# A change to a kernel

A Trainium2 kernel in Tile. Each change is traced through the code before it is run; then its result is given, and at the end why.

## The inputs

The reference program's inputs, by name, type and shape:

~~~text
x: float32 [6250, 128]
src: int32 [100000]
dst: int32 [100000]
edge_attr_16: float32 [100000, 16]
edge_type_8: int32 [100000]
edge_weight1: float32 [100000, 1]
L0_gnn_W_l: float32 [128, 128]
L0_gnn_b_l: float32 [128]
L0_gnn_W_r: float32 [128, 128]
L1_gnn_weight: float32 [8, 128, 128]
L1_gnn_bias: float32 [128]
L2_gnn_W: float32 [5, 256, 256]
L2_gnn_w_ih: float32 [768, 256]
L2_gnn_w_hh: float32 [768, 256]
L2_gnn_b_ih: float32 [768]
L2_gnn_b_hh: float32 [768]
L2_gnn_l0_w: float32 [256, 384]
L2_gnn_l0_b: float32 [256]
L2_gnn_l1_w: float32 [128, 256]
L2_gnn_l1_b: float32 [128]
L3_gnn_eW1: float32 [272, 128]
L3_gnn_eb1: float32 [128]
L3_gnn_eW2: float32 [128, 128]
L3_gnn_eb2: float32 [128]
L3_gnn_nW1: float32 [256, 128]
L3_gnn_nb1: float32 [128]
L3_gnn_nW2: float32 [128, 128]
L3_gnn_nb2: float32 [128]
~~~

## The kernel

This version passes the check below. Parts that the changes do not touch are left out, as marked.

~~~python
from contextlib import ExitStack
import concourse.bass as bass
import concourse.tile as tile
from concourse import mybir
from concourse.masks import make_identity
from concourse._compat import with_exitstack
F32 = mybir.dt.float32
BF16 = mybir.dt.bfloat16
I32 = mybir.dt.int32
AF = mybir.ActivationFunctionType
ALU = mybir.AluOpType
AX = mybir.AxisListType
P = 128
N, E, D = 6250, 100000, 128
NT = (N + P - 1) // P
NPAD = NT * P
EP, EC = 125, E // 125
EH = EC // 2
G = 2
GS = G * P
NG = E // GS + NT
W = NG * G
# ... lines 23 to 28 left out
RCH = 40
U = 12
US = 256
SU = 11
DW = 512
SLOTS = 18
NU = (N + U - 1) // U
NUR = 528
KH = (NT + 1) // 2
SLACK = 768
NK = (E + P - 1) // P
NKP = 7 * P
WB = 56
# ... lines 42 to 51 left out
def place(tc, sort, rows, ps, ident, ones, key_i, keep, last_i, k):
    nc = tc.nc
    jp = sort.tile([P, P], F32, name=f"jp{k}")
    nc.gpsimd.iota(jp, pattern=[[1, P]], base=0, channel_multiplier=-1, allow_small_or_imprecise_dtypes=True)
    before = sort.tile([P, P], F32, name=f"before{k}")
    nc.vector.tensor_scalar(before, jp, 0.0, None, op0=ALU.is_gt)
# ... lines 58 to 63 left out
    nc.gpsimd.iota(iota_g, pattern=[[1, NG]], base=0, channel_multiplier=0, allow_small_or_imprecise_dtypes=True)
    iota_p = sort.tile([P, 1], F32, name=f"iota_p{k}")
    nc.gpsimd.iota(iota_p, pattern=[[0, 1]], base=0, channel_multiplier=1, allow_small_or_imprecise_dtypes=True)
    def one_of(b, name):
        oh = sort.tile([EP, EC], BF16, tag="oh", bufs=3, name=name)
        nc.vector.tensor_scalar(oh, binf, float(b), None, op0=ALU.is_equal)
# ... lines 70 to 97 left out
    base = sort.tile([NT, 1], F32, tag="base", name=f"base{k}")
    nc.vector.tensor_copy(base, p_b[:NT, :1])
    base_s = sort.tile([NT, 1], F32, tag="base_s", name=f"base_s{k}")
    nc.vector.tensor_scalar(base_s, base, float(GS), None, op0=ALU.mult)
    pre = sort.tile([NT, EC], F32, tag="pre", name=f"pre{k}")
    nc.vector.scalar_tensor_tensor(pre, cur, base_s, cnt, op0=ALU.add, op1=ALU.subtract)
    first = sort.tile([NT, NG], F32, tag="first", name=f"first{k}")
    nc.vector.tensor_scalar(first, iota_g, base, None, op0=ALU.is_equal)
# ... lines 106 to 114 left out
    l0 = sort.tile([P, NT], F32, tag="l0", name=f"l0{k}")
    nc.vector.tensor_scalar(l0, p_l[:, :NT], 1.0, float(P), op0=ALU.subtract, op1=ALU.mult)
    nc.vector.tensor_scalar(last_i, l0, iota_p, None, op0=ALU.add)
# ... lines 118 to 137 left out
    nc.vector.scalar_tensor_tensor(row, p_i, float(W), t_i, op0=ALU.mult, op1=ALU.add)
    return row
@with_exitstack
def general(ctx: ExitStack, tc: tile.TileContext, a, out):
# ... lines 142 to 144 left out
    dram = ctx.enter_context(tc.tile_pool(name="dram", bufs=1, space=bass.MemoryType.DRAM))
# ... lines 146 to 150 left out
    nc.gpsimd.iota(iota_n, pattern=[[1, P]], base=0, channel_multiplier=0,
                   allow_small_or_imprecise_dtypes=True)
    iota_p = const.tile([P, 1], F32, name="iota_p")
    nc.gpsimd.iota(iota_p, pattern=[[0, 1]], base=0, channel_multiplier=1,
                   allow_small_or_imprecise_dtypes=True)
# ... lines 156 to 164 left out
    with tc.tile_pool(name="sort", bufs=1) as sort:
# ... lines 166 to 176 left out
        FB = 110
# ... lines 178 to 180 left out
        for w0 in range(0, W, FB):
            w1 = min(w0 + FB, W)
# ... lines 183 to 187 left out
        def scatter(rec, j, table, row, c, group):
            st = nc.gpsimd.indirect_dma_start(
                out=table, out_offset=bass.IndirectOffsetOnAxis(ap=row[:, c:c + 1], axis=0),
                in_=rec[:, j, :], in_offset=None)
            tc.declare_no_dep(st.ins, group=group, reason="rows of other edges")
            tc.add_to_no_dep_group(group, st.ins)
# ... lines 194 to 202 left out
        CB = 50
        attr = a["edge_attr_16"].rearrange("(p c) k -> p c k", p=EP)
        for c0 in range(0, EC, CB):
            at = sort.tile([EP, CB, 16], F32, tag="at", bufs=2, name=f"at{c0}")
# ... lines 207 to 304 left out
    with tc.tile_pool(name="l0", bufs=1) as l0:
# ... lines 306 to 351 left out
    with tc.tile_pool(name="l1", bufs=1) as l1:
# ... lines 353 to 380 left out
    with tc.tile_pool(name="l2", bufs=1) as l2:
# ... lines 382 to 393 left out
        w0 = load_w(l2, "l0_wT", 3, 256)
        b0 = load_c(l2, "l0_b", 2)
        w1 = load_w(l2, "l1_wT", 2, D)
        b1 = row_of("L2_gnn_l1_b", D)
        hT = l2.tile([P, 2, NPAD], F32, name="hT")
        wT_v = a["WT"].rearrange("l (k p) n -> l p k n", p=P)
        for layer in range(LAYERS):
            wT = l2.tile([P, 2, 256], F32, tag="wT", name=f"wT{layer}")
            nc.sync.dma_start(wT, wT_v[layer])
            wf = l2.tile([P, 2, 6 * D], F32, tag="wf", bufs=2, name=f"wf{layer}")
# ... lines 404 to 415 left out
            for t0, t1 in chunks:
                n = (t1 - t0) * P
                cs = slice(t0 * P, t1 * P)
                nm = f"{layer}_{t0}"
# ... lines 420 to 424 left out
                aT = l2.tile([P, 2, 512], F32, tag="aT", bufs=2, name=f"aT{nm}")
# ... lines 426 to 430 left out
                hold = [xT[:, cs]] if layer == 0 else [hT[:, 0, cs], hT[:, 1, cs]]
                new = []
# ... lines 433 to 481 left out
            y0 = l2.tile([P, 2, 512], F32, tag="aT", bufs=2, name=f"y0_{t0}")
# ... lines 483 to 498 left out
    with tc.tile_pool(name="l3", bufs=1) as l3:
# ... lines 500 to 522 left out
        for c0 in range(0, NG, RCH):
            c1 = min(c0 + RCH, NG)
# ... lines 525 to 530 left out
            for g in range(c0, c1):
# ... lines 532 to 534 left out
                aT = l3.tile([G * R2, P], F32, tag="aT3", bufs=3, name=f"aT3_{g}")
# ... lines 536 to 557 left out
        for t0, t1 in chunks:
# ... lines 559 to 564 left out
            aT = l3.tile([P, 512], F32, tag="aTn", bufs=2, name=f"aTn{t0}")
            nc.vector.tensor_copy(aT[:, :n], p[:, :n])
            p = ps(f"u_p{t0}")
            nc.tensor.matmul(p[:, :n], n1[:, 0, :], xT[:, t0 * P:t1 * P], start=True, stop=False)
            nc.tensor.matmul(p[:, :n], n1[:, 1, :], aT[:, :n], start=False, stop=True)
# ... lines 570 to 585 left out
def even(ctx: ExitStack, tc: tile.TileContext, a, out, rec_d, start_d, list_d, rc):
    nc = tc.nc
    const = ctx.enter_context(tc.tile_pool(name="fconst", bufs=1))
    dram = ctx.enter_context(tc.tile_pool(name="fdram", bufs=1, space=bass.MemoryType.DRAM))
# ... lines 590 to 593 left out
    nc.gpsimd.iota(iota_n, pattern=[[1, P]], base=0, channel_multiplier=0,
# ... lines 595 to 597 left out
    rec3_d = dram.tile([P * W3 + P * NK - E, R3], F32, name="rec3_d")
# ... lines 599 to 603 left out
    x1_d = dram.tile([NPAD, D], F32, name="x1_d")
    x2_d = dram.tile([NPAD, D], F32, name="x2_d")
    xT_d = dram.tile([P, NPAD], F32, name="xT_d")
    tab = [dram.tile([NPAD, 2 * D], F32, name="tab0")]
# ... lines 608 to 615 stand in the diff
    listed = [t for ts in sparse for t in ts]
    src_l = const.tile([P, len(listed), SLOTS], I32, name="src_l")
    loc_l = const.tile([P, len(listed), SLOTS], F32, name="loc_l")
    hots = [(i, j) for i in range(len(listed)) for j in range(SLOTS)]
    def split(pool, parts, v, shape, name, tag="rest"):
# ... lines 621 to 623 left out
        nc.scalar.copy(hi, v)
        nc.vector.tensor_tensor(r, v, hi, op=ALU.subtract)
        nc.scalar.copy(mid, r)
        nc.vector.tensor_tensor(lo, r, mid, op=ALU.subtract)
    def halve(parts, v):
        hi, lo = parts
        nc.scalar.copy(hi, v)
        nc.vector.tensor_tensor(lo, v, hi.bitcast(F32), op=ALU.subtract)
    def play(*events):
        for _, f in sorted((e for es in events for e in es), key=lambda e: e[0]):
# ... lines 634 to 654 left out
    def gather(dst, table, idx):
        nc.gpsimd.indirect_dma_start(out=dst, out_offset=None, in_=table,
                                     in_offset=bass.IndirectOffsetOnAxis(ap=idx, axis=0))
    def layer_norm(ys, dsts, nm):
# ... lines 659 to 664 left out
        v = work.tile([P, LNB], F32, tag="var", name=f"fvar{nm}")
        nc.vector.tensor_scalar(v[:, :m], mv[:, :m, 1], EPS, None, op0=ALU.add)
        r = work.tile([P, LNB], F32, tag="sq", name=f"fsd{nm}")
        nc.scalar.activation(r[:, :m], v[:, :m], AF.Sqrt)
        rs = work.tile([P, LNB], F32, tag="rs", name=f"frs{nm}")
        nc.vector.reciprocal(rs[:, :m], r[:, :m])
        for j, (y, d) in enumerate(zip(ys, dsts)):
# ... lines 672 to 675 left out
    with tc.tile_pool(name="f0", bufs=1) as l0, \
            tc.tile_pool(name="f0p", bufs=1, space=bass.MemoryType.PSUM) as psum:
# ... lines 678 to 691 left out
        for t0, t1 in chunks:
            xin = l0.tile([P, 4, D], F32, tag="xr", bufs=3, name=f"xin{t0}")
# ... lines 694 to 702 left out
        dst_l = l0.tile([P, len(listed), SLOTS], I32, name="dst_l")
        for i, ts in enumerate(sparse):
            _, at = nc.values_load_multi_w_load_instructions(
                start[0:1, NUR + 4 * i:NUR + 4 * i + len(ts)], engines=[ET.SP], min_val=0, max_val=E,
# ... lines 707 to 718 stand in the diff
        nc.gpsimd.iota(iota_k, pattern=[[1, KH * 2 * U]], base=0, channel_multiplier=0,
                       allow_small_or_imprecise_dtypes=True)
# ... lines 721 to 728 stand in the diff
                return
            d, b, n = blocks[i]
            recs[b] = rec = l0.tile([P, SU, 2, 2], F32, tag="recs", bufs=4, name=f"recs{b}")
            _, at = nc.values_load_multi_w_load_instructions(
                start[0:1, b:b + n], engines=[ET.SP], min_val=0, max_val=E,
                skip_runtime_bounds_check_because="counts of edges, none above their number")
            for u in range(n):
                nc.sync.dma_start(rec[:, u, :, :].rearrange("p j r -> p (j r)"),
                                  rec_d[bass.ds(at[u], US), :].rearrange("(p j) r -> p (j r)", p=P))
        def block_keys(i):
            if i >= len(blocks):
                return
            d, b, n = blocks[i]
            rec = recs.pop(b)
            keys[b] = key = l0.tile([P, SU, 2], F32, tag="key", bufs=3, name=f"key{b}")
            nc.vector.scalar_tensor_tensor(key[:, :n, :], rec[:, :n, :, 0], float(-1024 * b),
                                           iota_u[:, :n].unsqueeze(2).to_broadcast([P, n, 2]),
                                           op0=ALU.add, op1=ALU.subtract)
            ohss[b] = ohs = l0.tile([P, 2 * SU, P], BF16, tag="ohs", bufs=2, name=f"ohs{b}")
# ... lines 748 to 750 left out
        def hot_keys(b, u):
            ks = []
            for j in range(2):
                ohk = l0.tile([P, 2 * KH * U], BF16, tag="ohk", bufs=6, name=f"ohk{b}_{u}_{j}")
                nc.vector.tensor_scalar(ohk, iota_k, keys[b][:, u, j:j + 1], None, op0=ALU.is_equal)
                ks.append(ohk)
            hot[b, u] = ks
        def subtile(d, b, u, after):
            if after:
                hot_keys(*after)
# ... lines 761 to 775 stand in the diff
            if d >= len(dense):
                return
            parts[d, g] = xs = l0.tile([P, XG, 3, D], BF16, tag="xs", bufs=3, name=f"xs{d}_{g}")
            nc.sync.dma_start(xs.rearrange("p n q d -> p n (q d)"),
                              x_in[XG * g * P:XG * (g + 1) * P, :].rearrange("(n p) d -> p n d", p=P))
        def dense0(d, s):
# ... lines 782 to 784 left out
            for q in range(3):
                nc.tensor.matmul(sums["d", d], parts[d, g][:, s % XG, q, :], stages[d][:, s, :],
# ... lines 787 to 790 left out
            if s == NT - 1:
                aggT[dense[d]] = aT = l0.tile([P, DW], F32, tag="aT0", bufs=2, name=f"aT0_{d}")
                nc.scalar.copy(aT, sums.pop(("d", d)))
                del stages[d]
        def fetch0(k):
            if k >= len(hots):
                return
            i, j = hots[k]
            msgs[k] = msg = l0.tile([P, 3 * D], BF16, tag="msg", bufs=14, name=f"m0_{k}")
            gather(msg, x_in, src_l[:, i, j:j + 1])
        def hot0(k):
            if k >= len(hots):
                return
            i, j = hots[k]
            hot[k] = s = l0.tile([P, P], BF16, tag="S", bufs=8, name=f"s0_{k}")
            nc.vector.tensor_scalar(s, iota_h, loc_l[:, i, j:j + 1], None, op0=ALU.is_equal)
        def sparse0(k):
            i, j = hots[k]
# ... lines 809 to 813 left out
            nc.tensor.matmul(p[:, :3 * D], hot.pop(k), msgs.pop(k), start=(j == 0), stop=(j == SLOTS - 1))
            if j == SLOTS - 1:
                sums["t", listed[i]] = ag = l0.tile([P, D], F32, tag="ag0", bufs=4, name=f"ag0_{i}")
                nc.vector.tensor_reduce(ag, p[:, :3 * D].rearrange("p (q d) -> p d q", q=3), AX.X, ALU.add)
                del sums["s", i]
# ... lines 819 to 825 stand in the diff
            nc.scalar.copy(aggT[ts][:, j * P:(j + 1) * P], p[:, :P])
        def post(ts, at, by):
            m, n, r0 = len(ts), len(ts) * P, ts[0] * P
            h = {}
            ev = []
            def rows(d, w=D):
                return d[r0:r0 + n, :].rearrange("(n p) d -> p n d", p=P)
            def load():
                h["xr"] = xr = l0.tile([P, 4, D], F32, tag="xr", bufs=3, name=f"xr{r0}")
# ... lines 835 to 840 stand in the diff
                p = ps(f"{name}_p{r0}")
                for j in range(m):
                    nc.tensor.transpose(p[:, j * P:(j + 1) * P], h[key][:, j, :], ident)
                h[name] = xT = l0.tile([P, DW], F32, tag=name, bufs=2, name=f"{name}{r0}")
                nc.scalar.copy(xT[:, :n], p[:, :n])
            def out1():
                aT = aggT.pop(ts)
                p = ps(f"ol_p{r0}")
                for j in range(m):
                    nc.tensor.matmul(p[:, j * D:(j + 1) * D], aT[:, j * P:(j + 1) * P], w_l[:, 0, :], start=True, stop=True)
                h["o"] = o = l0.tile([P, 4, D], F32, tag="o", bufs=2, name=f"fo{r0}")
                for j in range(m):
                    nc.vector.scalar_tensor_tensor(o[:, j, :], p[:, j * D:(j + 1) * D], rc[:, ts[j]:ts[j] + 1], b_l,
                                                   op0=ALU.mult, op1=ALU.add)
            def out2():
                o = h["o"]
                p = ps(f"or_p{r0}")
# ... lines 858 to 861 left out
                sq = l0.tile([P, 4, D], F32, tag="x0", bufs=2, name=f"fsq{r0}")
                nc.scalar.activation(sq[:, :m, :], o[:, :m, :], AF.Square)
                h["x"] = sq
            def norm():
                sq = h["x"]
                ss = l0.tile([P, 4], F32, tag="ss", bufs=2, name=f"fss{r0}")
                nc.vector.tensor_reduce(ss[:, :m], sq[:, :m, :], AX.X, ALU.add)
                nc.vector.tensor_scalar(ss[:, :m], ss[:, :m], 1e-24, None, op0=ALU.max)
                nrm = l0.tile([P, 4], F32, tag="nrm", bufs=2, name=f"fnrm{r0}")
                nc.scalar.activation(nrm[:, :m], ss[:, :m], AF.Sqrt)
                h["nrm"] = nrm
            def normed():
                o = h["o"]
                rn = l0.tile([P, 4], F32, tag="rn", bufs=2, name=f"frn{r0}")
                nc.vector.reciprocal(rn[:, :m], h["nrm"][:, :m])
                for j in range(m):
                    nc.vector.scalar_tensor_tensor(o[:, j, :], o[:, j, :], rn[:, j:j + 1], h["xr"][:, j, :],
                                                   op0=ALU.mult, op1=ALU.add)
                x = h["x"]
                layer_norm([o[:, j, :] for j in range(m)], [x[:, j, :] for j in range(m)], f"a{r0}")
                nc.sync.dma_start(rows(x1_d), x[:, :m, :])
            def product(j, i):
                ht = l0.tile([P, 512], F32, tag="ht", bufs=3, name=f"fht{r0}_{j}_{i}")
                p = ps(f"fhw_p{r0}_{j}_{i}")
                nc.tensor.matmul(p, h["xT1"][:, j * P:(j + 1) * P], wr_f[:, i * 512:(i + 1) * 512], start=True, stop=True)
                nc.scalar.copy(ht, p)
                t = ts[j]
                nc.sync.dma_start(hw_v[t * P:(t + 1) * P, 4 * i:4 * i + 4], ht.rearrange("p (r d) -> p r d", d=D))
            seq = [load, lambda: turn("xr", "xT0"), out1, out2, norm, normed, None, None, lambda: turn("x", "xT1"), None]
            for j in range(m):
                for i in range(2):
                    seq.append(lambda j=j, i=i: product(j, i))
            for k, f in enumerate(seq):
                if f:
                    ev.append((at + (by - at) * k / len(seq), f))
            return ev
        with tc.manual_schedule(engines=FOUR):
# ... lines 899 to 906 left out
            order = [(d, b, u) for d, b, n in blocks for u in range(n)]
            hot_keys(*order[0][1:])
            events = []
            for g in range(3):
                events.append((0.8, lambda g=g: parts_load(0, g)))
            for d in range(len(dense)):
                mine = [o for o in order if o[0] == d]
                for k, (_, b, u) in enumerate(mine):
# ... lines 915 to 917 left out
                    i = [x[1] for x in blocks].index(b)
                    if u == 0 and i:
                        events.append((t - 1e-6, lambda i=i: block_load(i + 1)))
                    if u == 7 and i:
                        events.append((t - 2e-6, lambda i=i: block_keys(i + 1)))
                    events.append((t, lambda d=d, b=b, u=u, nxt=nxt: subtile(d, b, u, nxt)))
# ... lines 924 to 942 stand in the diff
    with ExitStack() as ctx1:
        l1 = ctx1.enter_context(tc.tile_pool(name="f1", bufs=1))
        psum = ctx1.enter_context(tc.tile_pool(name="f1p", bufs=1, space=bass.MemoryType.PSUM))
# ... lines 946 to 952 left out
        lt = l1t.enter_context(tc.tile_pool(name="f1t", bufs=1))
        whole = E // P
        q = whole // P
        def raw(name, dtype, pad, s):
# ... lines 957 to 960 left out
            nc.sync.dma_start(t[whole - q * P:NK - q * P, q, :E - whole * P],
                              s[whole * P:E].rearrange("(o p) -> o p", o=1))
# ... lines 963 to 977 left out
        nc.vector.scalar_tensor_tensor(f_r, typ_r, float(NPAD), src_r, op0=ALU.mult, op1=ALU.add)
# ... lines 979 to 983 left out
        base = lt.tile([P, NKP], F32, name="base")
        nc.gpsimd.iota(base, pattern=[[8, NKP]], base=-WB, channel_multiplier=0, allow_small_or_imprecise_dtypes=True)
# ... lines 986 to 992 left out
        def layer1(c, p):
# ... lines 994 to 998 left out
            aT = l1.tile([P, 512], F32, tag="aT1", bufs=2, name=f"aT1_{c}")
# ... lines 1000 to 1017 left out
        def fused():
            for layer in range(LAYERS):
                wT = l1.tile([P, 2, 256], F32, tag="wT", name=f"f_wT{layer}")
                nc.sync.dma_start(wT, wT_v[:, layer])
                wf = l1.tile([P, 2, 6 * D], F32, tag="wf", name=f"f_wf{layer}")
# ... lines 1023 to 1035 left out
        def by_edge(t, v, c0, c1, w=1):
# ... lines 1037 to 1039 left out
            o, c1 = (P - 1) * NK, min(c1, E - (P - 1) * NK)
# ... lines 1041 to 1055 left out
        nc.gpsimd.iota(odd_i, pattern=[[0, 1]], base=0, channel_multiplier=1)
# ... lines 1057 to 1066 left out
        CA = 32
        def products():
            for c in range(0, NK, 8):
                if c % CA == 0:
                    n = min(CA, NK - c)
                    raw_at = sort.tile([P, CA, 16], F32, tag="at", name=f"f_at{c}")
# ... lines 1073 to 1075 left out
                    at = sort.tile([P, CA, 4, 16], F32R, tag="at4", bufs=2, name=f"f_at4_{c}")
# ... lines 1077 to 1085 left out
                aT = sort.tile([P, 512], F32R, tag="aT3", bufs=2, name=f"aT3_{c}")
# ... lines 1087 to 1103 left out
        for k in range(NK):
# ... lines 1105 to 1114 left out
            w0 = 8 * k - WB
            lo, hi = max(w0, 0), min(w0 + P, NPAD)
            for c in range(lo // 512, (hi - 1) // 512 + 1):
                c0, c1 = chunks[c][0] * P, chunks[c][1] * P
                if c not in sums:
                    sums[c] = ps(f"sum1_{c}", "sum", 3)
                    nc.tensor.matmul(sums[c][:, :c1 - c0], ident, zero[:, :c1 - c0], start=True, stop=False)
                x0, x1 = max(lo, c0), min(hi, c1)
                nc.tensor.matmul(sums[c][:, x0 - c0:x1 - c0], msg, s[:, x0 - w0:x1 - w0],
# ... lines 1124 to 1126 left out
        for _ in placed:
            pass
        for _ in made:
            pass
        for _ in fusing:
            pass
    with tc.tile_pool(name="f2", bufs=1) as l2, \
            tc.tile_pool(name="f2p", bufs=1, space=bass.MemoryType.PSUM) as psum:
# ... lines 1135 to 1137 left out
        bih = load_c(l2, "b_ih", 6)
        bhh = load_c(l2, "b_hh", 6)
        brz = l2.tile([P, 4], F32, name="f_brz")
        nc.vector.tensor_add(brz, bih[:, :4], bhh[:, :4])
# ... lines 1142 to 1155 stand in the diff
            abs_[layer, d, g] = ab = l2.tile([P, SG, DW], BF16, tag="ab", bufs=6, name=f"ab{layer}_{d}_{g}")
# ... lines 1157 to 1163 stand in the diff
            afs[layer, d, g] = af = l2.tile([P, SG, DW], F32R, tag="af", bufs=3, name=f"af{layer}_{d}_{g}")
            nc.scalar.copy(af[:, :m, :], abs_.pop((layer, d, g))[:, :m, :])
        def hs_load(layer, g):
            s0, s1 = 7 * g, 7 * g + 7
            rows = tab[table(layer)][s0 * P:s1 * P, :].rearrange("(n p) d -> p n d", p=P)
            if layer == 0:
                for q in range(2):
                    nc.sync.dma_start(hs[:, s0:s1, q, 0, :].bitcast(F32), rows[:, :, q * D:(q + 1) * D])
            else:
                nc.sync.dma_start(hs[:, s0:s1].rearrange("p n q k d -> p n (q k d)").bitcast(F32), rows)
# ... lines 1174 to 1180 stand in the diff
            if s == 0:
                for k in ks:
                    sums[layer, d, k] = ps(f"ag_p{layer}_{d}_{k}", "ag", 2)
            g = s // SG
# ... lines 1185 to 1193 left out
            if s == NT - 1:
                aggT[layer, 2 * d] = aT = l2.tile([P, 2, DW], F32, tag="aT", name=f"aT{layer}_{2 * d}")
                for k in ks:
                    nc.scalar.copy(aT[:, k, :], sums.pop((layer, d, k)))
        def fetch(layer, k):
            if k >= len(hots):
                return
            i, j = hots[k]
            w = 2 * D if layer == 0 else 4 * D
            msgs[layer, k] = msg = l2.tile([P, 4 * D], F32R, tag="msg", bufs=AHEAD + 1, name=f"m2_{layer}_{k}")
            gather(msg[:, :w].bitcast(F32), tab[table(layer)], src_l[:, i, j:j + 1])
        def hot2(layer, k):
            if k >= len(hots):
                return
            i, j = hots[k]
            hot[layer, k] = s = l2.tile([P, P], F32R, tag="S", bufs=8, name=f"s2_{layer}_{k}")
            nc.vector.tensor_scalar(s, iota_h, loc_l[:, i, j:j + 1], None, op0=ALU.is_equal)
        def sparse2(layer, k):
            w = D if layer == 0 else 2 * D
            i, j = hots[k]
            fetch(layer, k + AHEAD)
# ... lines 1215 to 1218 left out
            nc.tensor.matmul(p[:, :2 * w], hot.pop((layer, k)), msgs.pop((layer, k))[:, :2 * w],
                             start=(j == 0), stop=(j == SLOTS - 1))
            if j == SLOTS - 1:
                sums[layer, "a", i] = ag = l2.tile([P, 2 * D], F32, tag="ag", bufs=2, name=f"ag2_{layer}_{i}")
                nc.vector.tensor_reduce(ag[:, :w], p[:, :2 * w].rearrange("p (q d) -> p d q", q=2), AX.X, ALU.add)
                del sums[layer, "s", i]
        def turned(layer, i):
            ks = [0] if layer == 0 else [0, 1]
# ... lines 1227 to 1233 stand in the diff
            for k in ks:
                nc.tensor.transpose(p[:, k * P:(k + 1) * P], ag[:, k * D:(k + 1) * D], ident)
            nc.vector.tensor_copy(aggT[layer, c][:, :len(ks), x:x + P],
# ... lines 1237 to 1243 stand in the diff
            else:
                nc.sync.dma_start(t[:, :, :n], hT_d[c].rearrange("p (k n) -> p k n", k=2))
        def gates(layer, c, at, by):
            ks = [0] if layer == 0 else [0, 1]
            n = len(steps[c]) * P
            nm = f"{layer}_{c}"
            v = {}
# ... lines 1251 to 1257 stand in the diff
                    v[name, f] = ps(f"{name}{nm}_{f}")
                p = v[name, f]
                for i, k in enumerate(ks):
                    if of == "hold":
                        w, src = whh, v["hold"][:, k, :n]
                    else:
                        w, src = wfs[layer], aggT[layer, c][:, k, :n]
                    nc.tensor.matmul(p[:, :n], w[:, k, ms], src, start=(start and i == 0),
                                     stop=(stop and i == len(ks) - 1))
            def r_in(f):
                part("r", 0, f, "agg", False, True)
                v["R", f] = r = l2.tile([P, DW], F32, tag="r", bufs=2, name=f"r_{nm}_{f}")
                nc.scalar.activation(r[:, :n], v.pop(("r", f))[:, :n], AF.Sigmoid, bias=brz[:, f:f + 1])
            def h_in(f):
                part("h", 2, f, "hold", True, True)
# ... lines 1273 to 1277 left out
            def z_in(f):
# ... lines 1279 to 1281 left out
                v["Z", f] = z = l2.tile([P, DW], F32, tag="z", name=f"z_{nm}_{f}")
                nc.scalar.activation(z[:, :n], v.pop(("z", f))[:, :n], AF.Sigmoid, bias=brz[:, 2 + f:3 + f])
                v["N", f] = ng = l2.tile([P, DW], F32, tag="ng", name=f"ng_{nm}_{f}")
                nc.scalar.activation(ng[:, :n], r[:, :n], AF.Tanh, bias=bih[:, 4 + f:5 + f])
            def end(f):
                r, z, ng = v.pop(("R", f)), v.pop(("Z", f)), v.pop(("N", f))
                to = new[layer, c][:, f, :n]
                if f in ks:
                    nc.vector.tensor_sub(r[:, :n], v["hold"][:, f, :n], ng[:, :n])
                    nc.vector.tensor_mul(r[:, :n], r[:, :n], z[:, :n])
                    nc.vector.tensor_add(to, r[:, :n], ng[:, :n])
                else:
                    nc.vector.tensor_mul(r[:, :n], z[:, :n], ng[:, :n])
                    nc.vector.tensor_sub(to, ng[:, :n], r[:, :n])
            def done():
                del aggT[layer, c]
                nc.scalar.dma_start(hT_d[c].rearrange("p (k n) -> p k n", k=2), new[layer, c][:, :, :n])
            seq = [held]
            for f in range(2):
                seq += [lambda f=f: part("r", 0, f, "hold", True, False), lambda f=f: r_in(f), lambda f=f: h_in(f),
                        lambda f=f: i_in(f), lambda f=f: part("z", 1, f, "hold", True, False), lambda f=f: z_in(f),
                        lambda f=f: end(f)]
            seq += [None, done]
            return [(at - 0.12, lambda: hold_load(layer, c))] + [(at + (by - at) * k / len(seq), f) for k, f in enumerate(seq) if f]
        def rows(layer, c, at, by):
            ts = steps[c]
            ev = []
            for g in range(len(ts)):
                v = {}
                def turn(g=g, v=v):
                    p = ps(f"hr_p{layer}_{c}_{g}")
                    for k in range(2):
                        nc.tensor.transpose(p[:, k * P:(k + 1) * P], new[layer, c][:, k, g * P:(g + 1) * P], ident)
                    v["r2"] = r2 = l2.tile([P, 2, 2 * D], F32R, tag="r2", bufs=4, name=f"r2_{layer}_{c}_{g}")
                    halve([r2[:, q, :] for q in range(2)], p[:, :2 * D])
                    if g + 1 == len(ts):
                        del new[layer, c]
                def store(g=g, v=v):
                    nc.scalar.dma_start(tab[table(layer + 1)][(ts[0] + g) * P:(ts[0] + g + 1) * P, :],
                                        v.pop("r2").rearrange("p q d -> p (q d)").bitcast(F32))
                t = at + (by - at) * g / len(ts)
# ... lines 1323 to 1329 left out
        def scatter(c, apart=False):
            if apart:
                nc.gpsimd.memset(apart_by, 0.0)
            if c % CB == 0:
                rec_load(c // CB + 3)
            st = nc.gpsimd.indirect_dma_start(
                out=rec3_d, out_offset=bass.IndirectOffsetOnAxis(ap=row3[:, c:c + 1], axis=0),
# ... lines 1337 to 1346 stand in the diff
                add(-1, lambda g=g: hs_load(0, g))
            add(-0.9, lambda: wf_load(0))
            for g in range(6):
                add(-1, lambda g=g: ab_load(0, 0, g))
            for g in range(2):
                add(-0.5, lambda g=g: ab_cast(0, 0, g))
            for b in range(3):
                add(-0.5, lambda b=b: rec_load(b))
# ... lines 1355 to 1361 stand in the diff
                    if layer < LAYERS - 1:
# ... lines 1363 to 1382 stand in the diff
                        add(t + 0.03, lambda layer=layer, i=i: turned(layer, i))
                        c = chunk_of[listed[i]]
                        if listed[i] == steps[c][-1]:
                            events += gates(layer, c, t + 0.05, t + 0.17)
                            if layer < LAYERS - 1:
# ... lines 1388 to 1394 stand in the diff
    last3 = ctx.enter_context(tc.tile_pool(name="f3x", bufs=1))
    h = last3.tile([P, NT, D], F32, name="f_h")
    with tc.tile_pool(name="f2m", bufs=1) as l2, \
            tc.tile_pool(name="f2mp", bufs=1, space=bass.MemoryType.PSUM) as psum:
        w0 = load_w(l2, "l0_wT", 3, 256)
        b0 = load_c(l2, "l0_b", 2)
        w1 = load_w(l2, "l1_wT", 2, D)
        b1 = all_of(l2, "L2_gnn_l1_b", D)
        for c, ts in enumerate(steps):
            m, n, t0 = len(ts), len(ts) * P, ts[0]
# ... lines 1405 to 1408 left out
            xr = l2.tile([P, 4, D], F32, tag="xr2", bufs=3, name=f"xr2_{c}")
            nc.sync.dma_start(xr[:, :m, :], x2_d[t0 * P:t0 * P + n, :].rearrange("(n p) d -> p n d", p=P))
            y0 = l2.tile([P, 2, 512], F32, tag="y0", bufs=2, name=f"f_y0_{c}")
            cat = [hT[:, 0, :n], hT[:, 1, :n], xT[:, :n]]
            for f in range(2):
                p = psum.tile([P, 512], F32, tag="y0", bufs=4, name=f"f_y0_p{c}_{f}")
                for k in range(3):
                    nc.tensor.matmul(p[:, :n], w0[:, k, f * P:(f + 1) * P], cat[k], start=(k == 0), stop=(k == 2))
                nc.scalar.activation(y0[:, f, :n], p[:, :n], AF.Relu, bias=b0[:, f:f + 1])
            p = psum.tile([P, 512], F32, tag="y1", bufs=4, name=f"f_y1_p{c}")
            for j in range(m):
                for k in range(2):
                    nc.tensor.matmul(p[:, j * D:(j + 1) * D], y0[:, k, j * P:(j + 1) * P], w1[:, k, :],
                                     start=(k == 0), stop=(k == 1))
            for j in range(m):
                y = h[:, t0 + j, :]
                nc.vector.tensor_tensor(y, p[:, j * D:(j + 1) * D], b1, op=ALU.add)
                nc.vector.scalar_tensor_tensor(y, y, 0.0, xr[:, j, :], op0=ALU.max, op1=ALU.add)
            layer_norm([h[:, t, :] for t in ts], [h[:, t, :] for t in ts], f"c{c}")
    with tc.tile_pool(name="f3", bufs=1) as l3, \
            tc.tile_pool(name="f3p", bufs=1, space=bass.MemoryType.PSUM) as psum:
# ... lines 1430 to 1441 left out
        nc.gpsimd.iota(iota_w, pattern=[[1, 512]], base=0, channel_multiplier=0, allow_small_or_imprecise_dtypes=True)
        own = l3.tile([P, 4], F32, name="own_src")
        nc.gpsimd.iota(own, pattern=[[P, 4]], base=0, channel_multiplier=1, allow_small_or_imprecise_dtypes=True)
# ... lines 1445 to 1507 left out
        def add(i):
            m = groups[i][2]
            msg, rg = held[i]["msg"], held[i]["rg"]
            nc.vector.tensor_add(msg[:, :m, :], msg[:, :m, :], rg[:, :m, :D])
# ... lines 1512 to 1537 left out
        def first(i):
# ... lines 1539 to 1582 left out
        def gathered(i):
# ... lines 1584 to 1592 left out
            if stop:
                t0, t1 = chunks[c]
                aT = l3.tile([P, 512], F32, tag="aTn", bufs=2, name=f"f_aTn{c}")
# ... lines 1596 to 1621 left out
        with tc.manual_schedule(engines=FOUR):
            last_i = len(groups) - 1
            def at(i, f):
# ... lines 1625 to 1659 left out
def place_src(tc, sort, ps, ident, key_i, row):
    nc = tc.nc
    jp = sort.tile([P, P], F32, name="g_jp")
    nc.gpsimd.iota(jp, pattern=[[1, P]], base=0, channel_multiplier=-1, allow_small_or_imprecise_dtypes=True)
    before = sort.tile([P, P], F32, name="g_before")
    nc.vector.tensor_scalar(before, jp, 0.0, None, op0=ALU.is_gt)
# ... lines 1666 to 1671 left out
    first = sort.tile([NT, 1], F32, name="g_first")
# ... lines 1673 to 1679 left out
        nc.vector.tensor_scalar(oh, binf, float(b), None, op0=ALU.is_equal)
# ... lines 1681 to 1699 left out
    base = sort.tile([NT, 1], F32, name="g_base")
    nc.vector.tensor_add(base, p_b[:NT, :1], first)
    pre = sort.tile([NT, NK], F32, name="g_pre")
    nc.vector.scalar_tensor_tensor(pre, cur, base, cnt, op0=ALU.add, op1=ALU.subtract)
# ... lines 1704 to 1724 left out
    nc.vector.scalar_tensor_tensor(row, p_i, float(W3), t_i, op0=ALU.mult, op1=ALU.add)
    rest = P * NK - E
    beyond = sort.tile([1, rest], I32, name="g_beyond")
    nc.gpsimd.iota(beyond, pattern=[[1, rest]], base=P * W3, channel_multiplier=0)
# ... lines 1729 to 1732 left out
    nc.gpsimd.iota(q, pattern=[[0, 2]], base=0, channel_multiplier=1)
# ... lines 1734 to 1737 left out
    nc.gpsimd.iota(r, pattern=[[1, NT]], base=0, channel_multiplier=0)
# ... lines 1739 to 1745 left out
def gnn_kernel(ctx: ExitStack, tc: tile.TileContext, a, out):
    nc = tc.nc
    keep = ctx.enter_context(tc.tile_pool(name="keep", bufs=1))
    dram = ctx.enter_context(tc.tile_pool(name="pdram", bufs=1, space=bass.MemoryType.DRAM))
    rec_d = dram.tile([E + US, 2], F32, name="rec_d")
    start_d = dram.tile([NUR + 64], I32, name="start_d")
    list_d = dram.tile([2, E + SLOTS * P], I32, name="list_d")
# ... lines 1753 to 1755 left out
    with tc.tile_pool(name="prep", bufs=1) as prep, \
# ... lines 1757 to 1773 left out
        nc.gpsimd.iota(node, pattern=[[1, NPAD]], base=0, channel_multiplier=0, allow_small_or_imprecise_dtypes=True)
        own = prep.tile([P, NT], F32, name="own")
        nc.gpsimd.iota(own, pattern=[[P, NT]], base=0, channel_multiplier=1, allow_small_or_imprecise_dtypes=True)
        even_row = prep.tile([1, NUR], F32, name="even_row")
        nc.gpsimd.iota(even_row, pattern=[[E * U // N, NUR]], base=0, channel_multiplier=0,
                       allow_small_or_imprecise_dtypes=True)
# ... lines 1780 to 1787 left out
        nc.vector.tensor_scalar(row_f, p_r[:, :NT], float(EP - 1), None, op0=ALU.min)
# ... lines 1789 to 1791 left out
        for t in range(NT):
            g = prep.tile([P, EC], I32, tag="grow", bufs=6, name=f"grow{t}")
            nc.gpsimd.indirect_dma_start(out=g, out_offset=None, in_=dst_v,
                                         in_offset=bass.IndirectOffsetOnAxis(ap=row_i[:, t:t + 1], axis=0))
# ... lines 1796 to 1798 left out
        first = prep.tile([P, NT], F32, name="first")
        nc.vector.scalar_tensor_tensor(first, row_f, float(EC), inrow, op0=ALU.mult, op1=ALU.add)
        p_t = psum.tile([P, 512], F32, name="p_t")
        nc.tensor.transpose(p_t[:NT, :P], first, ident)
# ... lines 1803 to 1806 left out
        nc.vector.memset(tail, float(E))
# ... lines 1808 to 1816 left out
        at = prep.tile([1, NUR], F32, name="at")
        nc.vector.memset(at, float(E))
        whole = NPAD // U
        nc.sync.dma_start(at[:, :whole], node_d[:whole * U].rearrange("(o u k) -> o u k", o=1, k=U)[:, :, 0])
        at_i = prep.tile([1, NUR], I32, name="at_i")
        nc.vector.tensor_scalar(at_i, at, 0.0, float(E), op0=ALU.max, op1=ALU.min)
# ... lines 1823 to 1831 stand in the diff
        order = pre("order")
        nc.vector.tensor_tensor(order, d_f[:, :EC], d_f[:, 1:], op=ALU.is_gt)
        nc.vector.tensor_reduce(wrong[:EP, :], order, AX.X, ALU.max)
        p_w = psum.tile([P, 512], F32, name="p_w")
        miss = prep.tile([1, NUR], F32, name="miss")
        nc.vector.tensor_sub(miss[:, :NU], at[:, :NU], even_row[:, :NU])
# ... lines 1838 to 1840 left out
        nc.vector.tensor_scalar(amiss[:, 1:2], m[:, 0:1], float(SLACK), None, op0=ALU.is_gt)
        nc.vector.tensor_reduce(m[:, 1:2], miss[:, :NU], AX.X, ALU.min)
        nc.vector.tensor_scalar(amiss[:, 2:3], m[:, 1:2], float(-SLACK), None, op0=ALU.is_lt)
        room = prep.tile([1, NUR], F32, name="room")
        nc.vector.tensor_sub(room[:, :NU], at[:, 1:NU + 1], at[:, :NU])
        nc.vector.tensor_reduce(m[:, 2:3], room[:, :NU], AX.X, ALU.max)
        nc.vector.tensor_scalar(amiss[:, 3:4], m[:, 2:3], float(US), None, op0=ALU.is_gt)
# ... lines 1848 to 1851 left out
        per = prep.tile([EP, NT], F32, name="per")
        for t in range(NT):
            same = pre("same", BF16, tag="same", bufs=2)
            nc.vector.tensor_scalar(same, bins, float(t), 0.0, op0=ALU.is_equal, op1=ALU.add,
                                    accum_out=per[:, t:t + 1])
        jp = prep.tile([P, P], F32, name="p_jp")
        nc.gpsimd.iota(jp, pattern=[[1, P]], base=0, channel_multiplier=-1, allow_small_or_imprecise_dtypes=True)
        before = prep.tile([P, P], F32, name="p_before")
        nc.vector.tensor_scalar(before, jp, 0.0, None, op0=ALU.is_ge)
        upto, quad_of = chunk_masks(nc, prep, before, "p")
        nc.tensor.matmul(p_w[:NT, 4:5], per, ones_f[:EP, :], start=True, stop=True)
# ... lines 1863 to 1866 left out
        nc.gpsimd.iota(even_q, pattern=[[0, 1]], base=2048, channel_multiplier=2048,
# ... lines 1868 to 1872 left out
        nc.gpsimd.iota(last_t, pattern=[[0, 1]], base=0, channel_multiplier=1, allow_small_or_imprecise_dtypes=True)
        nc.vector.tensor_scalar(last_t, last_t, float(NT - 1), None, op0=ALU.is_equal)
# ... lines 1875 to 1951 left out
~~~

## The check

Each version is built for the chip and then run in the instruction-level simulator with its race detector on. The run must end, and the outputs must be finite and agree with the reference within bounds. A version can fail by a data race, a semaphore race, a deadlock, NaN or inf, wrong values, a read of memory that it has not written, or a refusal by the build. The simulator fills memory that was never written with NaN and refuses most reads of bytes that still belong to an earlier tile. Tile gives a tile its slot at its first write; tiles of one tag take their slots in the order in which the code first writes them, while other ready work may be reordered; a deadlock over slots is found when the kernel is built. The race detector takes semaphore waits and drains, with what follows from them, as order. Queue order serves between TensorE's matmuls and transposes, except in the row-tile case below; on another engine it does not order a compute instruction's write after an earlier compute instruction's read, whatever the distance. It also counts as data races, when nothing orders them, two engines on one PSUM bank and 32-partition quadrant, reads included; two matmuls from different row tiles of one tiling mode into one bank and quadrant; and two Pool instructions in which different Q7 cores both read or both write the same 16 partitions, the cores being counted from each operand's start partition. A wait on an engine's compute instruction covers its earlier compute instructions. Most reads of SBUF or PSUM bytes last written under another tensor's name are refused, padding included.

## Change 1, to the kernel above

~~~diff
--- before.py
+++ after.py
@@ -608,8 +608,8 @@
     tab += [dram.tile([NPAD, 4 * D], F32, name=f"tab{i}") for i in (1, 2)]
     wf_d = dram.tile([LAYERS * P, 12 * D], F32, name="wf_d")
     last = N - (NT - 1) * P
-    steps = [r for t in range(0, NT - 1, 6) for r in (range(t, t + 4), range(t + 4, t + 6))] + [range(NT - 1, NT)]
-    dense, sparse = steps[0:16:2], steps[1::2] + steps[16:]
+    steps = [r for t in range(0, NT, 7) for r in (range(t, t + 4), range(t + 4, t + 7))]
+    dense, sparse = steps[0::2], steps[1::2]
     chunk_of = {t: c for c, ts in enumerate(steps) for t in ts}
     adj_d = [dram.tile([P, NT * DW], BF16, name=f"adj_d{i}") for i in range(len(dense))]
     hT_d = [dram.tile([P, 2 * len(ts) * P], F32, name=f"hT_d{c}") for c, ts in enumerate(steps)]
@@ -707,12 +707,11 @@
                 skip_runtime_bounds_check_because="counts of edges, none above their number")
             for j in range(len(ts)):
                 for to, k in ((src_l, 0), (dst_l, 1)):
-                    nc.sync.dma_start(to[:, 2 * i + j, :], list_d[k, bass.ds(at[j], SLOTS * P)]
+                    nc.sync.dma_start(to[:, 3 * i + j, :], list_d[k, bass.ds(at[j], SLOTS * P)]
                                       .rearrange("(p s) -> p s", p=P))
         first_l = l0.tile([P, len(listed)], F32, name="first_l")
-        nc.gpsimd.iota(first_l[:, :16], pattern=[[6 * P, 8], [P, 2]], base=4 * P, channel_multiplier=0,
+        nc.gpsimd.iota(first_l, pattern=[[7 * P, 7], [P, 3]], base=4 * P, channel_multiplier=0,
                        allow_small_or_imprecise_dtypes=True)
-        nc.gpsimd.memset(first_l[:, 16:], float((NT - 1) * P))
         nc.vector.tensor_tensor(loc_l, dst_l, first_l.unsqueeze(2).to_broadcast([P, len(listed), SLOTS]),
                                 op=ALU.subtract)
         iota_k = l0.tile([P, KH * 2 * U], FP16, name="iota_k")
@@ -721,8 +720,10 @@
         iota_u = l0.tile([P, SU], F32, name="iota_u")
         nc.gpsimd.iota(iota_u, pattern=[[1024, SU]], base=0, channel_multiplier=0,
                        allow_small_or_imprecise_dtypes=True)
-        each = -(-DW // U)
-        blocks = [(d, ts[0] * P // U + u, min(SU, each - u)) for d, ts in enumerate(dense) for u in range(0, each, SU)]
+        blocks = []
+        for d, ts in enumerate(dense):
+            b0, b1 = ts[0] * P // U, -(-(ts[0] * P + DW) // U)
+            blocks += [(d, b, min(SU, b1 - b)) for b in range(b0, b1, SU)]
         recs, keys, ohss, stages, hot, msgs, sums, aggT, parts = ({} for _ in range(9))
         def block_load(i):
             if i >= len(blocks):
@@ -761,15 +762,15 @@
             if d not in stages:
                 stages[d] = l0.tile([P, 2 * KH, DW], BF16, tag="stage", bufs=2, name=f"stage{d}")
             c = (b + u) * U - dense[d][0] * P
-            w = min(U, DW - c)
+            c0, c1 = max(c, 0), min(c + U, DW)
             p = ps(f"adj_p{b}_{u}", "adj", 2, 1024)
             for j, ohk in enumerate(hot.pop((b, u))):
                 for q in range(2):
                     nc.tensor.matmul(p[:, q * 512:q * 512 + KH * U], ohss[b][:, 2 * u + j, :],
                                      ohk[:, q * KH * U:(q + 1) * KH * U], start=(j == 0), stop=(j == 1))
-            nc.scalar.copy(stages[d][:, :, c:c + w].rearrange("p (q b) d -> p q b d", q=2),
+            nc.scalar.copy(stages[d][:, :, c0:c1].rearrange("p (q b) d -> p q b d", q=2),
                            p.rearrange("p (q n) -> p q n", q=2)[:, :, :KH * U]
-                           .rearrange("p q (b d) -> p q b d", d=U)[:, :, :, :w])
+                           .rearrange("p q (b d) -> p q b d", d=U)[:, :, :, c0 - c:c1 - c])
         def stored(d):
             nc.sync.dma_start(adj_d[d].rearrange("p (t n) -> p t n", n=DW), stages[d][:, :NT, :])
         def parts_load(d, g):
@@ -819,7 +820,7 @@
         def turned0(t):
             ts = steps[chunk_of[t]]
             if t == ts[0]:
-                aggT[ts] = l0.tile([P, 2 * P], F32, tag="aT0s", bufs=2, name=f"aT0s_{t}")
+                aggT[ts] = l0.tile([P, 3 * P], F32, tag="aT0s", bufs=2, name=f"aT0s_{t}")
             j = t - ts[0]
             p = ps(f"agT_p{t}")
             nc.tensor.transpose(p[:, :P], sums.pop(("t", t)), ident)
@@ -835,6 +836,7 @@
                 if ts[-1] == NT - 1:
                     nc.vector.memset(xr[:, m - 1, :], 0.0)
                     nc.sync.dma_start(xr[:last, m - 1, :], a["x"][(NT - 1) * P:N, :])
+                    nc.sync.dma_start(xr[:, :m - 1, :], a["x"][r0:(NT - 1) * P, :].rearrange("(n p) d -> p n d", p=P))
                 else:
                     nc.sync.dma_start(xr[:, :m, :], rows(a["x"]))
             def turn(key, name):
@@ -924,19 +926,19 @@
                 events.append((d + 1, lambda d=d: stored(d)))
                 for s in range(NT):
                     events.append((d + 1 + (s + 0.5) / NT, lambda d=d, s=s: dense0(d, s)))
-                events += post(dense[d], d + 2.02, d + 2.95 if d < 7 else d + 2.5)
+                events += post(dense[d], d + 2.02, d + 2.95 if d < 6 else d + 2.5)
             for k in range(len(hots)):
-                t = 0.3 + 8.2 * (k + 0.5) / len(hots)
+                t = 0.3 + 7.2 * (k + 0.5) / len(hots)
                 events.append((t, lambda k=k: sparse0(k)))
                 i, j = hots[k]
                 if j == SLOTS - 1:
                     events.append((t + 0.05, lambda i=i: turned0(listed[i])))
                     ts = steps[chunk_of[listed[i]]]
                     if listed[i] == ts[-1]:
-                        events += post(ts, t + 0.08, t + 1.0 if i < 13 else t + 0.6)
+                        events += post(ts, t + 0.08, t + 1.0 if i < 18 else t + 0.6)
             for c in range(NC3):
                 w0, w1 = (c * K3 + KFULL, (c + 1) * K3) if c < NC3 - 1 else (c * K3, W3)
-                events.append((0.5 + c * 0.5, lambda w0=w0, w1=w1: nc.sync.dma_start(
+                events.append((0.5 + c * 0.4, lambda w0=w0, w1=w1: nc.sync.dma_start(
                     rec3_v[:, w0:w1, :], fill3.to_broadcast([P, w1 - w0, R3]))))
             play(events)
     later = ctx.enter_context(tc.tile_pool(name="flater", bufs=1))
@@ -1142,14 +1144,14 @@
         hs = l2.tile([P, NT, 2, 2, D], F32R, name="hs")
         wfs, abs_, afs, sums, aggT, new, hold, msgs, hot, recs = ({} for _ in range(10))
         AHEAD = 6
-        BETWEEN = 30
+        BETWEEN = 24
         apart_by = l2.tile([1, 1], F32, name="apart_by")
         CB = 2
         SG = 2
         NG2 = -(-NT // SG)
         def ab_load(layer, d, g):
             if g >= NG2:
-                layer, d, g = (layer, d + 1, g - NG2) if d < 7 else (layer + 1, 0, g - NG2)
+                layer, d, g = (layer, d + 1, g - NG2) if d < 6 else (layer + 1, 0, g - NG2)
             if layer == LAYERS:
                 return
             s0, s1 = g * SG, min(g * SG + SG, NT)
@@ -1157,7 +1159,7 @@
             nc.sync.dma_start(ab[:, :s1 - s0, :].rearrange("p s n -> p (s n)"), adj_d[d][:, s0 * DW:s1 * DW])
         def ab_cast(layer, d, g):
             if g >= NG2:
-                layer, d, g = (layer, d + 1, g - NG2) if d < 7 else (layer + 1, 0, g - NG2)
+                layer, d, g = (layer, d + 1, g - NG2) if d < 6 else (layer + 1, 0, g - NG2)
             if layer == LAYERS:
                 return
             m = min(SG, NT - g * SG)
@@ -1174,7 +1176,7 @@
         def table(layer):
             return 0 if layer == 0 else 1 + layer % 2
         def wf_load(layer):
-            wfs[layer] = wf = l2.tile([P, 2, 6 * D], F32, tag="wf", bufs=2, name=f"f_wf{layer}")
+            wfs[layer] = wf = l2.tile([P, 2, 6 * D], F32, tag="wf", name=f"f_wf{layer}")
             nc.sync.dma_start(wf.rearrange("p k n -> p (k n)"), wf_d[layer * P:(layer + 1) * P, :])
         def dense2(layer, d, s):
             ks = [0] if layer == 0 else [0, 1]
@@ -1227,7 +1229,7 @@
             t = listed[i]
             c = chunk_of[t]
             if t == steps[c][0]:
-                aggT[layer, c] = l2.tile([P, 2, 2 * P], F32, tag="aTs", bufs=2, name=f"aT{layer}_{c}")
+                aggT[layer, c] = l2.tile([P, 2, 3 * P], F32, tag="aTs", bufs=2, name=f"aT{layer}_{c}")
             x = (t - steps[c][0]) * P
             ag = sums.pop((layer, "a", i))
             p = ps(f"agT_p{layer}_{i}")
@@ -1237,7 +1239,7 @@
                                   p[:, :len(ks) * P].rearrange("p (k n) -> p k n", n=P))
         def hold_load(layer, c):
             n = len(steps[c]) * P
-            hold[layer, c] = t = l2.tile([P, 2, DW if n == DW else 2 * P], F32, tag="hold" + ("" if n == DW else "s"),
+            hold[layer, c] = t = l2.tile([P, 2, DW if n == DW else 3 * P], F32, tag="hold" + ("" if n == DW else "s"),
                                          name=f"hold{layer}_{c}")
             if layer == 0:
                 nc.sync.dma_start(t[:, 0, :n], xT_d[:, steps[c][0] * P:steps[c][0] * P + n])
@@ -1251,7 +1253,7 @@
             def held():
                 v["hold"] = hold.pop((layer, c))
                 kind = "" if n == DW else "s"
-                new[layer, c] = l2.tile([P, 2, DW if n == DW else 2 * P], F32, tag="new" + kind, name=f"new{nm}")
+                new[layer, c] = l2.tile([P, 2, DW if n == DW else 3 * P], F32, tag="new" + kind, name=f"new{nm}")
             def part(name, block, f, of, start, stop):
                 ms = slice((2 * block + f) * P, (2 * block + f + 1) * P)
                 if start:
@@ -1337,10 +1339,10 @@
                 in_=recs[c // CB][:, c % CB, :], in_offset=None)
             tc.declare_no_dep(st.ins, group="f_rec3", reason="rows of other edges")
             tc.add_to_no_dep_group("f_rec3", st.ins)
-        S0, SR = 0.6, 0.9
+        S0, SR = 0.6, 0.948
         with tc.manual_schedule(engines=FOUR):
             events = []
-            T = 8
+            T = 7
             def add(t, f):
                 events.append((t, f))
             for g in range(7):
@@ -1355,7 +1357,7 @@
             scattered = 0
             for layer in range(LAYERS):
                 o = layer * T
-                for d in range(8):
+                for d in range(T):
                     for s in range(NT):
                         add(o + d + (s + 0.5) / NT, lambda layer=layer, d=d, s=s: dense2(layer, d, s))
                     events += gates(layer, 2 * d, o + d + 1.005, o + d + 1.305)
@@ -1363,20 +1365,20 @@
                         events += rows(layer, 2 * d, o + d + 1.36, o + d + 1.48)
                 if layer < LAYERS - 1:
                     for g in range(6):
-                        add(o + 7 + (g + 1) / 7 + 0.02, lambda layer=layer, g=g: hs_load(layer + 1, g))
-                    add(o + 8.5, lambda layer=layer: hs_load(layer + 1, 6))
-                    add(o + 6.5, lambda layer=layer: wf_load(layer + 1))
+                        add(o + 6 + (g + 1) / 7 + 0.02, lambda layer=layer, g=g: hs_load(layer + 1, g))
+                    add(o + 7.5, lambda layer=layer: hs_load(layer + 1, 6))
+                    add(o + 7.6, lambda layer=layer: wf_load(layer + 1))
                 s0 = S0 if layer else 0.0
-                per = SR if layer else 0.93
+                per = SR if layer else 1.0
                 for k in range(AHEAD):
                     add(o + s0 - 0.05, lambda layer=layer, k=k: fetch(layer, k))
                 for k in range(6):
                     add(o + s0 - 0.05, lambda layer=layer, k=k: hot2(layer, k))
                 for k in range(len(hots)):
                     i, j = hots[k]
-                    t = o + s0 + per * (k + 0.5) / 36
+                    t = o + s0 + per * (k + 0.5) / 54
                     add(t, lambda layer=layer, k=k: sparse2(layer, k))
-                    if layer and k % 7 in (0, 2, 4, 6) and k + AHEAD < len(hots) and scattered < NK:
+                    if layer and k % 2 == 0 and k + AHEAD < len(hots) and scattered < NK:
                         add(t + 1e-6, lambda c=scattered: scatter(c))
                         scattered += 1
                     if j == SLOTS - 1:
@@ -1388,7 +1390,7 @@
                                 events += rows(layer, c, t + 0.2, t + 0.24)
                 if layer < LAYERS - 1:
                     for k in range(BETWEEN):
-                        add(o + s0 + per * 8.32 + 0.4 * k / BETWEEN, lambda c=scattered: scatter(c, True))
+                        add(o + s0 + per * 6.83 + 0.4 * k / BETWEEN, lambda c=scattered: scatter(c, True))
                         scattered += 1
             assert scattered == NK, scattered
             play(events)
@@ -1823,9 +1825,8 @@
         nc.sync.dma_start(start_d[:NUR].rearrange("(o n) -> o n", o=1), at_i)
         tiles_i = prep.tile([1, 16, 4], I32, name="tiles_i")
         nc.vector.memset(tiles_i, 0)
-        nc.vector.tensor_scalar(tiles_i[:, :8, :2], first[0:1, :48].rearrange("o (c q j) -> o c q j", q=3, j=2)[:, :, 2, :],
+        nc.vector.tensor_scalar(tiles_i[:, :7, :3], first[0:1, :49].rearrange("o (c q) -> o c q", q=7)[:, :, 4:],
                                 0.0, float(E), op0=ALU.max, op1=ALU.min)
-        nc.vector.tensor_scalar(tiles_i[:, 8, :1], first[0:1, NT - 1:NT], 0.0, float(E), op0=ALU.max, op1=ALU.min)
         nc.sync.dma_start(start_d[NUR:].rearrange("(o n) -> o n", o=1), tiles_i.rearrange("o c j -> o (c j)"))
         wrong = prep.tile([P, 1], F32, name="wrong")
         nc.vector.memset(wrong, 0.0)
~~~

### Trace

1. Diff in order.
 - `steps`/`dense`/`sparse`: groups of 4 and 3 tiles.
 - List loads: index `3 * i + j`; `first_l` becomes one iota.
 - `blocks`: start at `ts[0] * P // U`. `subtile`: clips `c0:c1` of `stages[d]`; PSUM `p` is read at an offset.
 - `aT0s`: 3P wide. `load`: one more DMA into `xr`.
 - Layer-0 event times: 8 becomes 7 groups.
 - `BETWEEN` 24; `d < 6` in `ab_load`/`ab_cast`; `wf` has one slot; `aTs`, `holds`, `news` are 3P wide.
 - `S0, SR`, `T`, `hs_load`/`wf_load` times, the scatter choice and the BETWEEN time.
 - `tiles_i`: one tensor_scalar.

2. Groups. NT = 49, so t = 0, 7, ..., 42 gives 14 steps. Dense groups are 0-3, 7-10, ..., 42-45, and sparse groups 4-6, ..., 46-48. That is 7 dense groups, 21 listed tiles and 378 hots. `steps[2d]` is dense, which is what `gates(layer, 2 * d, ...)` expects. `chunk_of` covers all 49 tiles, with 48 in step 13.

3. Lists. `first[0:1, :49]` as (7, 7) sliced `[:, :, 4:]` gives tiles 7c+4 to 7c+6, written to `tiles_i[:, :7, :3]`. The reader takes `NUR + 4 * i` with `len(ts)` = 3 entries, which is row i. `first_l` element 3i+j is 4P + 7P·i + P·j: entry 0 is 512, entry 10 (i = 3, j = 1) is 3328 = 26·128, and entry 20 is 6144 = 48·128. The iota fills all 21 columns, so the removed memset leaves nothing unwritten. `src_l` and `dst_l` are filled for 3i+j = 0..20.

4. Adjacency blocks. Does a start that is not a multiple of 12 leave a hole in `stage`? For d = 0, b runs 0..42; the last has c = 504 and c1 = 512. For d = 1, 896 // 12 = 74, c = -8, c0 = 0, c1 = 4, PSUM columns 8:12; b1 = 118, and the last has c = 508, columns 0:4. For d = 4, b0 = 298, c = -8, b1 = 342. For d = 6, 448..490, again c = 504. Every column 0..511 is written once, source and destination widths agree, and `p` still comes from both matmuls. Counts are 43, 44, 43, 43, 44, 43, 43, so each final block has 10 or 11 units and the `u == 7` trigger exists. Ranges of different d do not meet, so keys `b` stay unique; the largest, 490, is below NU = 521.

5. `load` for tiles 46-48: memset of `xr[:, 2, :]`, then its first 106 rows (6250 - 6144) by DMA, then `xr[:, :2, :]` from rows 5888 to 6144. All three tiles have bytes before `turn`. The new DMA is disjoint from the other writes.

6. Layer-0 slots. Sparse hots run 0.3 to 7.5, one group per 1.03; a post lasts 0.92, the last one 0.52. Dense posts start at d + 2.02 and last 0.93, the last one 0.48. `xT1` lives from step 8 of 16 or 18 to the end, so at most two overlap: dense 5 lives 7.43-7.95, the last sparse from about 7.83 to 8.09, dense 6 from 8.23. Two slots serve. `aT0s` is popped in `out1` before the group after next begins.

7. Layer order of tables. `hs_load(layer+1, g)` needs the stored rows of tiles 7g..7g+6 earlier in the code. For g = 5, at o + 6.877, the dense rows run to 6.48 and the sparse rows to about 0.6 + 0.948·6 + 0.24 = 6.52. For g = 6, at o + 7.5, dense rows end by 7.48 and sparse near 7.467; the exact offset of `store` is left out. Overwriting `hs` at 6 + (g+1)/7 + 0.02 comes after `dense2` d = 6 read s = 7g+6 at 6 + (7g+6.5)/49. The first `fetch` of the next layer is at 7.55, after those stores. Tables alternate, so no live one is overwritten.

8. Does one `wf` slot stall? The last gates of a layer end at 7.227 + 0.17 = 7.40 (sparse) and 7.305 (dense); `wf_load` is at 7.6; the next first use is 8.005. All readers precede the new write. Dense `aT`, allocated near d + 0.99, follows gates that ended at d + 0.305. `holds` and `news` have a period of 0.948 against a life near 0.24.

9. Scatter count. `LAYERS` is left out. The old code gives 171 per later layer plus 30 between layers, and reaches exactly 782 only with LAYERS = 5. New: even k below 372 gives 186; 3·186 + 4·24 = 654, and the last layer needs 128 of its 186. The assertion holds.

10. Scatter order. Layer 1 sparse scatters are c = 24..209; k = 368 falls at 7.0692 and k = 370 at 7.1043. BETWEEN starts at 0.6 + 0.948·6.83 = 7.0748, then 7.0915. So the order is 208, 210, 211, 209, 212. Does this break `rec_load`? c = 210 loads rec 108 while 209 has not yet read rec 104. Rec 105 was loaded long before, so 210 and 211 can issue. The slot count of that tag is left out. With four slots, the load of 108 waits for a slot to come free, at the latest after 209. On Pool, only 210, 211 and the gathers of k = 375 and 376 precede 209. Those gathers need messages 368 and 369 consumed by TensorE, whose `ab` tiles were requested six groups earlier. No edge leads from 108 back to 209, so the wait ends. Every scatter still happens once, to distinct rows; an apart one keeps its memset.

11. Operands and space. The Trainium skill states that a matmul output fits one bank; three transposes of 128 fp32 fill 1536 of 2048 bytes, and VectorE and ScalarE may read PSUM as they do here. In f2, growth is 2048 (`aTs`) + 1024 + 1024 + 576 (lists) = 4672 bytes against 6144 freed by `wf`. In f0, growth is 1024 (`aT0s`) + 576 + 288 + 16 = 1904 bytes; its total cannot be formed.

12. Forecast. Indices, clipping, counts and table order close on printed lines. The riskiest change is the out-of-order scatter around c = 209, closed by rec 105 being loaded well before 210, so no cycle forms; the unseen slot count and the 1.9 KiB in f0 remain as doubt. A pass is expected.

Verdict before the run: it passes the check (chance of passing: 70 in 100).

### Result

The version passed the check. It also gave the right result on a Trainium2 chip.

## Why change 1 passed

A near version read memory that it had not written, or went out of bounds:

~~~text
RuntimeError: Attempt to read data for sbuf tensor xr5888_10115 (id: 2059) accessed memory that's potentially conflicting with
  - xr3584_8548 (line 835, id: 1745)
~~~

From that version to this one:

~~~diff
--- before.py
+++ after.py
@@ -837,4 +837,5 @@
                     nc.vector.memset(xr[:, m - 1, :], 0.0)
                     nc.sync.dma_start(xr[:last, m - 1, :], a["x"][(NT - 1) * P:N, :])
+                    nc.sync.dma_start(xr[:, :m - 1, :], a["x"][r0:(NT - 1) * P, :].rearrange("(n p) d -> p n d", p=P))
                 else:
                     nc.sync.dma_start(xr[:, :m, :], rows(a["x"]))
~~~

The place most easily broken is the last group. Before the change `range(NT - 1, NT)` stood alone, so in `load` m = 1 and the memset plus the DMA of `xr[:last, m - 1, :]` covered all of `xr` that is used. Now that group is tiles 46-48, r0 = 46·128 = 5888, m = 3, and the same two lines write only `xr[:, 2, :]`. `turn("xr", "xT0")` transposes all three tiles, and `normed` adds `h["xr"][:, j, :]` for each.

The added DMA into `xr[:, :m - 1, :]` from rows 5888 to 6144 of `a["x"]` writes the other two.

The near version lacks exactly that line. Its message refuses a read of `xr5888`, whose bytes still conflict with `xr3584`. Tag `xr` has three slots, and by event times the loads run 3584 (6.02), 4992 (about 6.54), 4480 (7.02), 5888 (about 7.57). The last thus takes the slot of 3584, matching the name. The reader is likely the first `scalar_tensor_tensor` in `normed`; the message does not name it.

The deciding rule comes from the check as stated and the message: most reads of SBUF bytes last written under another tile's name are refused.

The trace in hindsight. The forecast was right. Step 5 decided it: it lists the memset, the 106-row DMA and the new DMA of rows 5888 to 6144, and finds bytes in all three tiles before `turn`. The last step instead names the scatter order around c = 209 as the riskiest change, though the near version failed at the line of step 5.

Step 10 rested on the left-out slot count of the records' tag, step 7 on the left-out offset of `store`, and step 11 left the f0 total unformed. The pass settles that the build fits and that no slot wait deadlocks.

To carry over. When a regrouping makes an edge case cover several tiles where it covered one, check that its special load writes every tile that later loops over m read.
